# Graph network: attention layers, edge convolution, cross attention and ten-step propagation

A Trainium2 kernel in raw Bass, and a series of changes to it. Each change is traced through the code, then its result is given.

Edges are first sorted by node block, with ranks and offsets computed on the tensor, scalar and vector engines, scattered to `rows_dst` and `rows_src`, and counted into `cnt_d`, `low_d` and `far_d`. Three GAT layers, an edge layer and a cross-attention layer follow; in each, the tensor engine runs dense stages through the banks of `ps`, the scalar engine evacuates them, and `edge_pass` accumulates messages into banks 0 to 4. `S_np` counts finished tensor stages and `S_ne` counts evacuations, so one orders the other over `ps`, `xT` and `hT`. A last phase multiplies the count matrix `C` with the three-part bf16 array `U` for `K_STEPS` steps, adding the `low` part only where `flag` is set. All engines run in one block, ordered by counting semaphores written by hand.

## The inputs

The reference program's inputs, by name, type and shape:

~~~text
x: float32 [3125, 96]
src: int32 [50000]
dst: int32 [50000]
edge_attr_32: float32 [50000, 32]
L0_gnn_W: float32 [3, 96, 96]
L0_gnn_att_src: float32 [3, 4, 24]
L0_gnn_att_dst: float32 [3, 4, 24]
L0_gnn_bias: float32 [3, 96]
L1_gnn_We: float32 [32, 96]
L1_gnn_be: float32 [96]
L1_gnn_W1: float32 [96, 96]
L1_gnn_b1: float32 [96]
L1_gnn_W2: float32 [96, 96]
L1_gnn_b2: float32 [96]
L1_gnn_gamma: float32 [96]
L1_gnn_beta: float32 [96]
L2_gnn_qW: float32 [96, 96]
L2_gnn_kW: float32 [96, 96]
L2_gnn_vW: float32 [96, 96]
~~~

## The kernel

This version passes the check below. Parts that the changes do not touch are left out, as marked.

~~~python
import concourse.bass as bass
from concourse import mybir
from contextlib import ExitStack
P = 128
N, E, D, EA = 3125, 50000, 96, 32
NB = (N + P - 1) // P
NLAST = N - (NB - 1) * P
EP, EJ = 125, 400
NCH = 416
SLOTS = NCH * P
ROWS = SLOTS + 3 * EJ
NOKEY = 4095
BS, BPB = 102, 5
BIG = 1e30
NTILE = 48
KL = 4
NWL = 21
GL, H, C_H = 3, 4, 24
NP = NB * P
GR = NCH // 4
K_STEPS, ALPHA, BETA = 10, 0.1, 0.9
THETA = BETA ** K_STEPS + ALPHA * sum(BETA ** i for i in range(K_STEPS))
def build(nc, x, src, dst, attr, W, att_src, att_dst, bias, We, be, W1, b1, W2, b2, gamma, beta, qW, kW, vW, out):
    f32, i32, bf16, f16 = mybir.dt.float32, mybir.dt.int32, mybir.dt.bfloat16, mybir.dt.float16
    ALU, ACT, AX = mybir.AluOpType, mybir.ActivationFunctionType, mybir.AxisListType
    ctx = ExitStack()
    with ctx:
        pb = lambda n, s, d: ctx.enter_context(nc.psum_tensor(n, s, d))
        sem = lambda n: ctx.enter_context(nc.semaphore(n))
        at = [(nc.sbuf_base + 31) // 32 * 32]
        def sb(name, shape, dt, region=at):
            size = 1
            for s in shape[1:]:
                size *= s
            size *= {f32: 4, i32: 4, bf16: 2, f16: 2}[dt]
            t = nc.alloc_sbuf_tensor_at(name, shape, dt, offset=region[0])
            region[0] += (size + 31) // 32 * 32
            assert region[0] <= nc.sbuf_usable_end, (name, region[0])
            return t
        rows_dst = nc.dram_tensor("rows_dst", [ROWS, 2 + EA], f32)
        rows_src = nc.dram_tensor("rows_src", [ROWS, 2], f32)
        cnt_d = nc.dram_tensor("cnt_d", [NB, P, N], bf16)
        low_d = nc.dram_tensor("low_d", [NB, P, N], bf16)
        far_d = nc.dram_tensor("far_d", [NB, P, N], bf16)
# ... lines 45 to 89 left out
        S = sb("S", [P, NB * (NCH + 4)], f32, so)
# ... lines 91 to 95 left out
        X = sb("X", [P, NB, D], f32, top)
        Y = sb("Y", [P, NB, D], f32, top)
# ... lines 98 to 113 left out
        Q = (N + 3) // 4
# ... lines 115 to 119 left out
        OHB = [sb(f"OHB{k}", [P, 4, P], bf16, pa) for k in range(4)]
        OH = [sb(f"OH{k}", [P, 4, P], f32, pa) for k in range(4)]
        OHT = [sb(f"OHT{k}", [P, 4, P], f32, pa) for k in range(2)]
        M = [sb(f"M{k}", [P, 4, BS], f32, pa) for k in range(2)]
        Z = [sb(f"Z{k}", [P, 4, D], f32, pa) for k in range(2)]
        z4 = [sb(f"z4{k}", [P, 4, 3, H], f32, pa) for k in range(2)]
        G = [sb(f"G{k}", [P, 4, 2 * D], f32, pa) for k in range(4)]
        AR = [sb(f"AR{k}", [P, 4, 2 + EA], f32, pa) for k in range(4)]
        eidx = sb("eidx", [P, 4, 4], i32, pa)
        mx4 = sb("mx4", [P, 4, H], f32, pa)
        mxt = sb("mxt", [P, 2, H], f32, pa)
        mt = sb("mt", [P, NB, H], f32, pa)
        pb1 = [pa[0]]
        GT = sb("GT", [P, NB, D + H], f32, pa)
        asrow = sb("asrow", [P, H, N], f32, pa)
        GT2 = sb("GT2", [P, NB, 2 * D], f32, [pb1[0]])
        T = sb("T", [P, NB, D], f32, pb1)
        C = sb("C", [P, NB, NP], bf16, pl3)
        U = [sb(f"U{k}", [P, NB, 3, D], bf16, pl3) for k in range(2)]
        w3 = sb("w3", [P, 4, D], f32, pl3)
        low = sb("low", [P, 5, P], bf16, pl3)
        assert max(pa[0], pb1[0], pl3[0]) <= xy_at, (pa, pb1, pl3, xy_at)
        cb = [at[0]]
        srt = sb("srt", [P, NCH, 2 + EA], f32, cb)
        iotas = sb("iotas", [P, N], f16, cb)
# ... lines 145 to 152 left out
        ps = pb("ps", [P, 8, 512], f32)
        admf = adm[:, :, :].rearrange("p a b -> p (a b)")
        psf = ps[:, :, :].rearrange("p a b -> p (a b)")
        S_key, S_attr, S_fill, S_const, S_zero = sem("S_key"), sem("S_attr"), sem("S_fill"), sem("S_const"), sem("S_zero")
        S_ohk, S_rank_mm, S_rank_used, S_cnt = sem("S_ohk"), sem("S_rank_mm"), sem("S_rank_used"), sem("S_cnt")
        S_tile = sem("S_tile")
        S_row, S_pay, S_stage = sem("S_row"), sem("S_pay"), sem("S_stage")
        S_scat = [sem(f"S_scat{h}") for h in range(4)]
        S_srt, S_srt1, S_tab = sem("S_srt"), sem("S_srt1"), sem("S_tab")
        S_dve = sem("S_dve")
        S_oh2, S_cmm, S_blk, S_evc, S_ctab, S_lowb, S_cout, S_lout, S_fout = (sem(n) for n in (
            "S_oh2", "S_cmm", "S_blk", "S_evc", "S_ctab", "S_lowb", "S_cout", "S_lout", "S_fout"))
        S_x, S_w, S_wl, S_np, S_ne, S_tabw, S_ready = (sem(n) for n in ("S_x", "S_w", "S_wl", "S_np", "S_ne", "S_tabw", "S_ready"))
# ... lines 166 to 175 left out
        tab_d = nc.dram_tensor("tab_d", [NP, D + H], f32)
        x1_d = nc.dram_tensor("x1_d", [NP, D], f32)
        kv_d = nc.dram_tensor("kv_d", [NP, 2 * D], f32)
        S_tick = {e: sem("S_tick_" + e) for e in ("pool", "act", "dve", "pe", "sp")}
        def hold(eng, name, s, value):
            eng.wait_ge(s, value)
            eng.sem_inc(S_tick[name], 1)
        def acc_done(gg):
            return gg + 3
        def msg_done(gg):
            return gg + 5
        def max_done(bb, quarter):
            return bb * (4 * H) + (quarter * H + 5 * H)
        S_pl = sem("S_pl")
        block = ctx.enter_context(nc.Block())
        NF = 8
        FC = NCH // NF
        TW = 20
        NT = EJ // TW
        @block.sync
        def _(sp):
            sp.wait_ge(S_zero, 1)
            sp.dma_start(keys[0][0:EP, :], dst.rearrange("(p j) -> p j", j=EJ)).then_inc(S_key, 16)
            sp.dma_start(keys[1][0:EP, :], src.rearrange("(p j) -> p j", j=EJ)).then_inc(S_key, 16)
            view = rows_dst[0:SLOTS, :].rearrange("(p c) w -> p c w", p=P)
            views = rows_src[0:SLOTS, :].rearrange("(p c) w -> p c w", p=P)
            sp.wait_ge(S_zero, 2)
            for k in range(NF):
                sp.dma_start(view[:, k * FC:(k + 1) * FC, :], fill[:, 0:FC, :]).then_inc(S_fill, 16)
            sp.dma_start(views, srt_s[:, :, :]).then_inc(S_fill, 16)
            sp.wait_ge(S_fill, 16 * (NF + 1))
            sp.dma_start(pay_d[0:EP, :, 2:], attr.rearrange("(p j) w -> p j w", j=EJ)).then_inc(S_attr, 16)
            for h in range(4):
                sp.wait_ge(S_scat[h], 16 * 100)
            sp.wait_ge(S_row, 2)
            sp.dma_start(srt[:, :, :], view).then_inc(S_srt, 16)
            with sp.Fori(0, NB) as b:
                sp.wait_ge(S_ctab, b * 3 + 4)
                sp.dma_start(cnt_d[bass.ds(b, 1), :, :].rearrange("a p n -> p (a n)"), cnt_b[:]).then_inc(S_cout, 16)
                sp.wait_ge(S_ctab, b * 3 + 6)
                sp.dma_start(far_d[bass.ds(b, 1), :, :].rearrange("a p n -> p (a n)"), far_b[:]).then_inc(S_fout, 16)
                sp.wait_ge(S_lowb, b + 2)
                sp.dma_start(low_d[bass.ds(b, 1), :, :].rearrange("a p n -> p (a n)"), low_b[:]).then_inc(S_lout, 16)
            sp.wait_ge(S_ready, 1)
            sp.dma_start(X[0:NLAST, NB - 1, :], x[(NB - 1) * P:N, :]).then_inc(S_wl, 16)
# ... lines 221 to 234 left out
            with sp.Fori(0, GL) as l:
                sp.wait_ge(S_ne, l * NTILE + 20)
                sp.dma_start(tab_d.rearrange("(b p) w -> p b w", p=P), GT[:]).then_inc(S_tabw, 16)
                with sp.Fori(0, NB) as b:
                    for k in range(4):
                        sp.wait_ge(S_max, max_done(l * NB + b - 1, k))
                        w = min(Q, N - k * Q)
                        sp.dma_start(far[k][:, 0:w], far_d[bass.ds(b, 1), :, k * Q:k * Q + w].rearrange("a p n -> p (a n)")).then_inc(S_far[k], 16)
            sp.wait_ge(S_x, GL + 2)
            sp.dma_start(x1_d.rearrange("(b p) w -> p b w", p=P), X[:]).then_inc(S_tabw, 16)
            with sp.Fori(0, GR // 4) as it:
                for k in range(4):
                    sp.wait_ge(S_tr, GL * GR + it * 4 + (k - 3))
                    sp.dma_start(AR[k][:], view[:, bass.ds(it * 16 + 4 * k, 4), :]).then_inc(S_ar[k], 16)
            sp.wait_ge(S_ne, GL * NTILE + 21 + 7 + 25)
            sp.dma_start(kv_d.rearrange("(b p) w -> p b w", p=P), GT2[:]).then_inc(S_tabw, 16)
            sp.wait_ge(S_cz, 1)
            for b in range(NB):
                sp.dma_start(C[:, b, 0:N], cnt_d[b, :, :]).then_inc(S_C, 16)
            sp.wait_ge(S_flag, 1)
            fl = sp.value_load(flag[0:1, 0:1], min_val=0, max_val=1)
            with sp.If(fl > 0):
                with sp.Fori(0, K_STEPS) as t:
                    with sp.Fori(0, NB - 1) as m:
                        for r in range(5):
                            sp.wait_ge(S_lowu, (t * NB + m) * 5 + r + 1)
                            sp.dma_start(low[:], low_d[5 * r:5 * r + 5, :, bass.ds(m * P, P)].rearrange("b p n -> p b n")).then_inc(S_low, 16)
                    for r in range(5):
                        sp.wait_ge(S_lowu, (t * NB + NB - 1) * 5 + r + 1)
                        sp.dma_start(low[:, :, 0:NLAST], low_d[5 * r:5 * r + 5, :, (NB - 1) * P:N].rearrange("b p n -> p b n")).then_inc(S_low, 16)
            sp.end_ifs()
            sp.wait_ge(S_out, 1)
# ... lines 267 to 270 left out
        def _(pool):
# ... lines 272 to 291 left out
            for s, (pay, rows) in enumerate(((pay_d, rows_dst), (pay_s, rows_src))):
# ... lines 293 to 297 left out
                def scatter16(it, s=s, pay=pay, rows=rows):
                    for h in range(4):
                        if s or not isinstance(it, int):
                            pool.wait_ge(S_scat[h], it * 64 + 1600 * s)
                            pool.sem_inc(S_tick['pool'], 1)
                        w = 2 if s else 2 + EA
                        nc.gpsimd.tensor_copy(stage_row[:, 4 * h:4 * h + 4, 0:w], pay[:, bass.ds(it * 16 + 4 * h, 4), :])
                        nc.gpsimd.tensor_copy(stage[:, 4 * h:4 * h + 4], rowi[s][:, bass.ds(it * 16 + 4 * h, 4)]).then_inc(S_stage, 1)
                        pool.wait_ge(S_stage, it * 4 + (h + 1 + s * 100))
                        pool.sem_inc(S_tick['pool'], 1)
                        for k in range(4):
# ... lines 309 to 312 left out
                scatter16(0)
                with pool.Fori(1, EJ // 16) as it:
                    scatter16(it)
                if s == 0:
                    for h in range(4):
                        pool.wait_ge(S_scat[h], 1600)
                    pool.wait_ge(S_row, 2)
                    nc.gpsimd.memset(bigc[:], BIG)
                    nc.gpsimd.iota(iotas[:], pattern=[[1, N]], base=-(N // 2), channel_multiplier=0,
                                   allow_small_or_imprecise_dtypes=True).then_inc(S_const, 1)
            for h in range(4):
                pool.wait_ge(S_scat[h], 16 * 200)
            pool.dma_start(srt_s[:, :, :], rows_src[0:SLOTS, :].rearrange("(p c) w -> p c w", p=P)).then_inc(S_srt1, 16)
            for sm in (S_cout, S_lout, S_fout):
                pool.wait_ge(sm, 16 * NB + 16)
            pool.wait_ge(S_cmm, NCH + 4)
            pool.wait_ge(S_tab, 2)
            nc.gpsimd.memset(X[:], 0.0)
            nc.gpsimd.memset(zer[:], 0.0)
            nc.gpsimd.memset(hmask[:], 1.0).then_inc(S_pl, 1)
            pool.wait_ge(S_pl, 5)
            nc.gpsimd.affine_select(out=hmask[:], in_=hmask[:], compare_op=ALU.is_ge, fill=0.0, base=0,
                                    pattern=[[-C_H, H]], channel_multiplier=1).then_inc(S_pl, 1)
            pool.wait_ge(S_pl, 6)
            nc.gpsimd.affine_select(out=hmask[:], in_=hmask[:], compare_op=ALU.is_ge, fill=0.0, base=C_H - 1,
                                    pattern=[[C_H, H]], channel_multiplier=-1).then_inc(S_ready, 1)
            def gather_pass(p, gg0, s, table, width):
                hold(pool, "pool", S_tabw, p)
                with pool.Fori(0, GR // 4) as it:
                    for k in range(4):
                        hold(pool, "pool", S_msg, msg_done(gg0 + it * 4 + k - 4))
                        nc.gpsimd.tensor_copy(eidx[:, k, :], gidx[s][:, bass.ds(it * 16 + 4 * k, 4)]).then_inc(S_ei, 1)
                        hold(pool, "pool", S_ei, gg0 + it * 4 + k + 1)
                        for c in range(4):
                            pool.indirect_dma_start(
                                out=G[k][:, c, 0:width], out_offset=None, in_=table[:, :],
                                in_offset=bass.IndirectOffsetOnAxis(ap=eidx[:, k, c:c + 1], axis=0)).then_inc(S_gat[k], 16)
            with pool.Fori(0, GL) as l:
                gather_pass(l * 16 + 16, l * GR, 0, tab_d, D + H)
# ... lines 352 to 354 left out
        def _(act):
            for s in range(2):
                for t in range(NT):
                    tt = s * NT + t
                    act.wait_ge(S_rank_mm, tt + 1)
                    if s and t == 0:
                        act.wait_ge(S_row, 1)
                    nc.scalar.activation(cnt[:].rearrange("p (b j) -> p b j", j=EJ)[:, :, t * TW:(t + 1) * TW],
                                         ps[:, 2 + tt % 2, 0:TW * NB].rearrange("p (j b) -> p b j", b=NB), ACT.Copy).then_inc(S_cnt, 1)
            act.wait_ge(S_srt, 16)
            act.wait_ge(S_row, 2)
            act.wait_ge(S_const, 2)
            act.sem_inc(S_evc, 7)
            act.sem_inc(S_ctab, 3)
            for sm in (S_cout, S_lout, S_fout):
                act.sem_inc(sm, 16)
            with act.Fori(0, NB) as b:
# ... lines 372 to 384 left out
            def evacuate(dst, src, t):
                act.wait_ge(S_np, t + 1)
                nc.scalar.activation(dst, src, ACT.Copy).then_inc(S_ne, 1)
            def evac_turned(t0):
                for t in range(7):
                    w = min(512, NP - 512 * t)
                    evacuate(xT[:, 512 * t:512 * t + w], ps[0:D, t, 0:w], t0 + t)
            def edge_pass(kind, gg0, z0):
                rows = EA if kind == "edge" else P
                def turned(g, k):
                    act.wait_ge(S_tr, gg0 + g + 1)
                    nc.scalar.activation(OHT[k % 2][0:rows, :, :].rearrange("p c w -> p (c w)"), ps[0:rows, 5, :], ACT.Copy).then_inc(S_oht, 1)
                def widened(g, k):
                    act.wait_ge(S_oh, gg0 + g + 1)
                    nc.scalar.activation(OH[k][:], OHB[k][:], ACT.Copy).then_inc(S_ohf, 1)
                def weights(g, k):
                    if kind == "edge":
                        act.wait_ge(S_ex, gg0 + g)
                    else:
                        act.wait_ge(S_z, z0 + (g + 1) * 3)
                        act.wait_ge(S_acc, acc_done(gg0 + g - 2))
                        nc.scalar.activation(M[k % 2][:, :, D:D + H], z4[k % 2][:, :, 2, :], ACT.Exp).then_inc(S_exp, 1)
                def step(it, k, left):
                    g = it * 4 + k
                    if left >= 1:
                        weights(g + 1, k + 1)
                    if left >= 2:
                        turned(g + 2, k + 2)
                    if left >= 3:
                        widened(g + 3, (k + 3) % 4)
                for k in range(3):
                    widened(k, k)
                turned(0, 0)
                weights(0, 0)
                turned(1, 1)
                with act.Fori(0, GR // 4 - 1) as it:
                    for k in range(4):
                        step(it, k, 4)
                for k in range(4):
                    step(GR // 4 - 1, k, 3 - k)
            roots = [0]
            def root(a):
                roots[0] += 1
                act.wait_ge(S_rtq, roots[0])
                nc.scalar.activation(a, a, ACT.Sqrt).then_inc(S_rtd, 1)
# ... lines 430 to 478 left out
        def _(pe):
# ... lines 480 to 494 left out
            with pe.Fori(0, NCH // 4) as it:
                for s in range(4):
# ... lines 497 to 499 left out
                    with pe.If(r > 0):
# ... lines 501 to 503 left out
                        for k in range(7):
                            w = min(512, N - 512 * k)
                            hold(pe, "pe", S_evc, b * 7 + k + 1)
                            mm = nc.tensor.matmul(ps[:, k, 0:w], ohd[s][:], ohs[s][:, 512 * k:512 * k + w], start=True, stop=True, skip_group_check=True)
                        mm.then_inc(S_cmm, 1)
                    pe.end_ifs()
                    with pe.If(r < 1):
                        for k in range(7):
                            w = min(512, N - 512 * k)
                            mm = nc.tensor.matmul(ps[:, k, 0:w], ohd[s][:], ohs[s][:, 512 * k:512 * k + w], start=False, stop=True, skip_group_check=True)
                        mm.then_inc(S_cmm, 1)
                    pe.end_ifs()
            pe.wait_ge(S_cmm, NCH + 4)
            pe.sem_inc(S_blk, 1)
            pe.sem_inc(S_acc, 2)
            pe.sem_inc(S_lowu, 1)
            def transposes(src, t0):
                for t in range(7):
                    for b in range(4 * t, min(4 * t + 4, NB)):
                        mm = nc.tensor.matmul(ps[0:D, t, (b % 4) * P:(b % 4 + 1) * P], src[:, b, :], ident[:], start=True, stop=True)
                    mm.then_inc(S_np, 1)
            def through(weight, src, t0):
                for t in range(7):
                    w = min(512, NP - 512 * t)
                    pe.wait_ge(S_ne, t0 - 7 + t + 1)
                    nc.tensor.matmul(ps[0:D, t, 0:w], weight, src[:, 512 * t:512 * t + w], start=True, stop=True).then_inc(S_np, 1)
            def edge_pass(kind, gg0):
                s = 1 if kind == "cross" else 0
                width = {"gat": D + H, "edge": D + 1, "cross": D + H + 1}[kind]
                terms = 2 * H if kind == "gat" else D
                def turn(g, k, use):
                    pe.wait_ge(S_oh, gg0 + g + 1)
                    if kind == "edge":
                        pe.wait_ge(S_ar[k], (use + 1) * 16)
                    for c in range(4):
                        if kind == "edge":
                            mm = nc.tensor.matmul(ps[0:EA, 5, c * P:(c + 1) * P], AR[k][:, c, 2:], ident[:], start=True, stop=True)
                        else:
                            mm = nc.tensor.matmul(ps[:, 5, c * P:(c + 1) * P], OHB[k][:, c, :], identb[:], start=True, stop=True)
                    mm.then_inc(S_tr, 1)
                def offsets(g):
                    off = []
                    for c in range(2):
                        v = pe.value_load(offt[s][0:1, bass.ds(g * 2 + c, 1)], min_val=0, max_val=2 ** 22 - 1)
                        off += [(v & 2047) * 2, (v >> 11) * 2]
                    return [nc.s_assert_within(o, 0, 4 * 512 + 4 * BS, skip_runtime_bounds_check_because="offsets of the blocks of a banked array") for o in off]
                def terms_of_keys(g, k):
                    if kind != "edge":
                        off = held[k] = offsets(g)
                    if kind == "gat":
                        pe.wait_ge(S_adm, gg0 + g + 1)
                    pe.wait_ge(S_msg, msg_done(gg0 + g - 3))
                    pe.wait_ge(S_oht, gg0 + g + 1)
                    for c in range(4):
                        o = ps[:, 6 + k % 2, c * P:c * P + terms]
                        if kind == "edge":
                            mm = nc.tensor.matmul(o, OHT[k % 2][0:EA + 1, c, :], We_sb[:], start=True, stop=True)
                        else:
                            mm = nc.tensor.matmul(o, OHT[k % 2][:, c, :], admf[:, bass.ds(off[c], terms)], start=True, stop=True)
                    mm.then_inc(S_ex, 1)
                def sums(g, k):
                    off = held[k] if k and kind != "edge" else offsets(g)
                    pe.wait_ge(S_ohf, gg0 + g + 1)
                    pe.wait_ge(S_msg, msg_done(gg0 + g))
                    for c in range(4):
                        mm = nc.tensor.matmul(psf[:, bass.ds(off[c], width)], OH[k][:, c, :], M[k % 2][:, c, 0:width],
                                              start=False, stop=True, skip_group_check=True)
                    mm.then_inc(S_acc, 1)
                def step(it, k, left):
                    g = it * 4 + k
                    if left >= 1:
                        terms_of_keys(g + 1, (k + 1) % 4)
                    if left >= 2:
                        turn(g + 2, (k + 2) % 4, it + (k >= 2))
                    sums(g, k)
                held = [None] * 4
                for k in range(5):
                    nc.tensor.matmul(ps[:, k, 0:BPB * BS], zer[:, 0:P], zer[:, 0:BPB * BS], start=True, stop=True, skip_group_check=True)
                turn(0, 0, 0)
                terms_of_keys(0, 0)
                turn(1, 1, 0)
                with pe.Fori(0, GR // 4 - 1) as it:
                    for k in range(4):
                        step(it, k, 4)
                for k in range(4):
                    step(GR // 4 - 1, k, 3 - k)
            with pe.Fori(0, GL) as l:
                t0 = l * NTILE
                pe.wait_ge(S_x, l + 1)
                pe.wait_ge(S_w, l + 1)
                transposes(X, t0)
                through(wcur[:], xT, t0 + 7)
                for k in range(5):
                    pe.wait_ge(S_ne, t0 + 7 + (5 * k + 4) // 4 + 1)
                    for b in range(5):
                        bb = 5 * k + b
                        nc.tensor.matmul(ps[:, k, b * BS:b * BS + D], xT[:, bb * P:(bb + 1) * P], wcur[:], start=True, stop=True)
                        mm = nc.tensor.matmul(ps[:, k, b * BS + D:b * BS + D + H], hT[:, bb * P:(bb + 1) * P], acur[:, 0:H], start=True, stop=True)
                    mm.then_inc(S_np, 1)
                for b in range(NB):
                    mm = nc.tensor.matmul(ps[:, 5, b * H:(b + 1) * H], hT[:, b * P:(b + 1) * P], acur[:, H:2 * H], start=True, stop=True)
                mm.then_inc(S_np, 1)
                for h in range(H):
                    for t in range(7):
                        w = min(512, N - 512 * t)
                        if h:
                            pe.wait_ge(S_ne, t0 + 20 + 7 * (h - 1) + t + 1)
                        else:
                            pe.wait_ge(S_ne, t0 + (14 + t + 1 if t < 5 else 20))
                        nc.tensor.matmul(ps[:, t, 0:w], abc[:, h, :], hT[:, 512 * t:512 * t + w], start=True, stop=True).then_inc(S_np, 1)
                pe.wait_ge(S_ne, t0 + NTILE)
                edge_pass("gat", l * GR)
            pe.wait_ge(S_x, GL + 2)
            edge_pass("edge", GL * GR)
            t0 = GL * NTILE
            pe.wait_ge(S_x, GL + 3)
            pe.wait_ge(S_oht, (GL + 1) * GR)
            transposes(T, t0)
            through(W1_sb[:], xT, t0 + 7)
            through(W2_sb[:], hT, t0 + 14)
            pe.wait_ge(S_ne, t0 + 21)
            pe.wait_ge(S_one, 1)
            for b in range(NB):
                mm = nc.tensor.matmul(ps[:, b // 5, (b % 5) * D:(b % 5 + 1) * D], hT[:, b * P:(b + 1) * P], ident[0:D, 0:D], start=True, stop=True)
            mm.then_inc(S_one, 1)
            pe.wait_ge(S_x, GL + 4)
            t0 += 21
            transposes(X, t0)
            t0 += 7
            for b in range(NB):
                pe.wait_ge(S_ne, t0 - 7 + b + 1 if b < 7 else t0 + b - 6)
                nc.tensor.matmul(ps[:, b % 7, 0:3 * D], xT[:, b * P:(b + 1) * P], Wkvq[:], start=True, stop=True).then_inc(S_np, 1)
            pe.wait_ge(S_ne, t0 + NB)
            edge_pass("cross", (GL + 1) * GR)
            pe.wait_ge(S_x, GL + 5)
            nc.tensor.matmul(ps[0:1, 7, 0:P], big_hit[:, 0:1], ident[:], start=True, stop=True).then_inc(S_flag, 1)
            pe.wait_ge(S_flag, 2)
            fl = pe.value_load(flag[0:1, 0:1], min_val=0, max_val=1)
            pe.wait_ge(S_C, 16 * NB)
            def propagate(with_low):
                with pe.Fori(0, K_STEPS // 2) as t2:
                    for half in range(2):
                        t = t2 * 2 + half
                        hold(pe, "pe", S_u, (t + 1) * NB)
                        with pe.Fori(0, 5) as it:
                            for k5 in range(5):
                                m = it * 5 + k5
                                hold(pe, "pe", S_u, (t + 1) * NB + m - 4)
                                o = ps[:, k5, 0:3 * D]
                                for k in range(NB):
                                    mm = nc.tensor.matmul(o, C[:, k, bass.ds(m * P, P)], U[half][:, k, :, :].rearrange("p a d -> p (a d)"),
                                                          start=(k == 0), stop=(k == NB - 1), skip_group_check=True)
                                    if k == 0 and with_low:
                                        for r in range(5):
                                            hold(pe, "pe", S_low, ((t * NB + m) * 5 + r + 1) * 16)
                                            for q in range(5):
                                                ml = nc.tensor.matmul(o, low[:, q, :], U[half][:, 5 * r + q, :, :].rearrange("p a d -> p (a d)"),
                                                                      start=False, stop=False, skip_group_check=True)
                                            ml.then_inc(S_lowu, 1)
                                mm.then_inc(S_y3, 1)
            with pe.If(fl < 1):
                propagate(False)
            pe.end_ifs()
            with pe.If(fl > 0):
                propagate(True)
            pe.end_ifs()
        @block.vector
        def _(dve):
            n, base = [0], [0]
            def link(ins):
                n[0] += 1
                ins.then_inc(S_dve, 1)
                dve.wait_ge(S_dve, base[0] + n[0])
# ... lines 677 to 679 left out
            link(nc.vector.tensor_copy(pay_s[:, :, 1], keys[1][:]))
            dve.wait_ge(S_fill, 16 * (NF + 1))
            nc.vector.tensor_copy(pay_d[:, :, 0], keys[1][:])
            nc.vector.tensor_copy(pay_d[:, :, 1], keys[0][:]).then_inc(S_pay, 2)
            for s in range(2):
                if s:
                    dve.wait_ge(S_row, 1)
                link(nc.vector.tensor_single_scalar(hi_i[:], keys[s][:], 7, ALU.arith_shift_right))
                link(nc.vector.tensor_copy(hi[:], hi_i[:]))
                hb = hi[:].unsqueeze(2).to_broadcast([P, EJ, NB])
                nc.vector.tensor_tensor(ohk[:], hb, iotab[:].unsqueeze(1).to_broadcast([P, EJ, NB]), ALU.is_equal).then_inc(S_ohk, 1)
                for t in range(NT):
                    tt = s * NT + t
                    dve.wait_ge(S_rank_mm, tt + 1)
                    tmp = S[:, 0:TW * NB].rearrange("p (j b) -> p j b", b=NB)
                    link(nc.vector.tensor_tensor(tmp, ps[:, tt % 2, 0:TW * NB].rearrange("p (j b) -> p j b", b=NB),
                                                 ohk[:, t * TW:(t + 1) * TW, :], ALU.mult))
                    nc.vector.tensor_reduce(rank[:, t * TW:(t + 1) * TW], tmp, AX.X, ALU.add).then_inc(S_rank_used, 1)
                    dve.wait_ge(S_rank_used, tt + 1)
                dve.wait_ge(S_cnt, (s + 1) * NT)
                Sf = S[:, 0:NB * EJ]
                link(nc.vector.tensor_tensor_scan(Sf, cnt[:], cnt[:], 0.0, ALU.add, ALU.max))
                send, before, tot, chn, cend, corr, tb, tc_ = (t25[:, k, :] for k in range(8))
                link(nc.vector.tensor_copy(send, Sf.rearrange("p (b j) -> p b j", j=EJ)[:, :, EJ - 1]))
                link(nc.vector.memset(before, 0.0))
                link(nc.vector.tensor_copy(before[:, 1:NB], send[:, 0:NB - 1]))
                link(nc.vector.tensor_tensor(tot, send, before, ALU.subtract))
                link(nc.vector.tensor_copy(t25i[:], tot))
                link(nc.vector.tensor_single_scalar(t25i[:], t25i[:], 7, ALU.arith_shift_right))
                link(nc.vector.tensor_copy(chn, t25i[:]))
                link(nc.vector.tensor_scalar_add(chn, chn, 1.0))
                link(nc.vector.tensor_tensor_scan(cend, chn, chn, 0.0, ALU.add, ALU.max))
                link(nc.vector.tensor_tensor(corr, cend, chn, ALU.subtract))
                link(nc.vector.scalar_tensor_tensor(corr, corr, float(P), before, ALU.mult, ALU.subtract))
                link(nc.vector.tensor_tensor(cnt[:], Sf, cnt[:], ALU.subtract))
                cv = cnt[:].rearrange("p (b j) -> p b j", j=EJ)
                link(nc.vector.tensor_tensor(cv, cv, corr.unsqueeze(2).to_broadcast([P, NB, EJ]), ALU.add))
                sv = Sf.rearrange("p (j b) -> p j b", b=NB)
                link(nc.vector.tensor_tensor(sv, cv.rearrange("p b j -> p j b"), ohk[:], ALU.mult))
                link(nc.vector.tensor_reduce(pos[:], sv, AX.X, ALU.add))
                link(nc.vector.tensor_tensor(pos[:], pos[:], rank[:], ALU.add))
                link(nc.vector.tensor_copy(posi[:], pos[:]))
                link(nc.vector.tensor_single_scalar(hi_i[:], posi[:], 7, ALU.arith_shift_right))
                link(nc.vector.tensor_copy(rank[:], hi_i[:]))
                link(nc.vector.scalar_tensor_tensor(pos[:], rank[:], -float(P), pos[:], ALU.mult, ALU.add))
                link(nc.vector.scalar_tensor_tensor(pos[:], pos[:], float(NCH), rank[:], ALU.mult, ALU.add))
                link(nc.vector.scalar_tensor_tensor(rank[:], hi[:], float(NB), trash[:], ALU.is_ge, ALU.mult))
                link(nc.vector.scalar_tensor_tensor(pos[:], hi[:], float(NB), pos[:], ALU.is_lt, ALU.mult))
                link(nc.vector.tensor_tensor(pos[:], pos[:], rank[:], ALU.add))
                NC4 = NCH + 4
                bv = S[:, :].rearrange("p (c b) -> p c b", b=NB)
                link(nc.vector.tensor_tensor(bv, cend.unsqueeze(1).to_broadcast([P, NC4, NB]),
                                             iotac[:].unsqueeze(2).to_broadcast([P, NC4, NB]), ALU.is_le))
                link(nc.vector.tensor_reduce(blk[s][:], bv, AX.X, ALU.add))
                link(nc.vector.tensor_scalar_min(blk[s][:], blk[s][:], float(NB - 1)))
                offf = S[:, 0:NC4]
# ... lines 736 to 750 left out
                    link(nc.vector.memset(lowat[:], 0))
                    link(nc.vector.tensor_copy(lowat[:, 1:NCH], S[:, 1:NCH]))
                    link(nc.vector.tensor_scalar(lastb[:, 0:GR], blk[0][:, 0:NCH].rearrange("p (g c) -> p c g", c=4)[:, 3, :], 4.0, None, ALU.mult))
                    link(nc.vector.tensor_tensor(lastb[:, 0:GR], lastb[:, 0:GR], lead[:], ALU.is_gt))
                    link(nc.vector.tensor_reduce(lastb[:, GR:GR + 1], lastb[:, 0:GR], AX.X, ALU.max))
                    link(nc.vector.tensor_copy(early[:, 0:1], lastb[:, GR:GR + 1]))
                nc.vector.tensor_copy(rowi[s][:], pos[:]).then_inc(S_row, 1)
            dve.wait_ge(S_srt, 16)
            def tables(s, rows):
                nc.vector.tensor_copy(gidx[s][:], rows[:, :, 0])
                link(nc.vector.memset(krel[s][:], float(NOKEY)))
                link(nc.vector.tensor_copy(krel[s][:, 0:NCH], rows[:, :, 1]))
                nc.vector.scalar_tensor_tensor(krel[s][:], blk[s][:], -float(P), krel[s][:], ALU.mult, ALU.add).then_inc(S_tab, 1)
                dve.wait_ge(S_tab, s + 1)
                link(nc.vector.tensor_copy(krelb[s][:], krel[s][:, 0:NCH]))
# ... lines 766 to 771 left out
            def low_part(b):
                dve.wait_ge(S_ctab, b * 3 + 6)
                dve.wait_ge(S_lout, b * 16 + 16)
                nc.vector.tensor_tensor(low_b[:], cnt32[:], cnt_b[:], ALU.subtract)
                dve.wait_ge(S_lowb, b + 1)
                nc.vector.tensor_tensor(csq[:], csq[:], sq1[:], ALU.max).then_inc(S_lowb, 1)
            with dve.Fori(0, NCH // 4) as it:
                for s in range(4):
# ... lines 780 to 804 left out
            def one_hots(s, g, k):
                kr = krelb[s][:, bass.ds(g * 4, 4)].unsqueeze(2).to_broadcast([P, 4, P])
                nc.vector.tensor_tensor(OHB[k][:], iota128b[:].unsqueeze(1).to_broadcast([P, 4, P]), kr, ALU.is_equal).then_inc(S_oh, 1)
# ... lines 808 to 825 left out
            def block_max(b, bb):
                for k in range(4):
                    max_quarter(b, bb, k)
# ... lines 829 to 850 left out
                def messages(g, k):
                    m = M[k % 2]
                    if kind == "edge":
                        dve.wait_ge(S_acc, acc_done(gg0 + g - 2))
                        dve.wait_ge(S_z, z0 + g + 1)
                        nc.vector.tensor_scalar(m[:, :, 0:D], Z[k % 2][:], 0.0, None, ALU.max).then_inc(S_msg, 1)
                    else:
                        heads = m[:, :, D:D + H].unsqueeze(3).to_broadcast([P, 4, H, C_H])
                        v = G[k][:, :, 0:D] if kind == "gat" else G[k][:, :, D:2 * D]
                        dve.wait_ge(S_exp, e0 + g + 1)
                        nc.vector.tensor_tensor(m[:, :, 0:D].rearrange("p c (h d) -> p c h d", h=H),
                                                v.rearrange("p c (h d) -> p c h d", h=H), heads, ALU.mult).then_inc(S_msg, 1)
# ... lines 863 to 903 left out
            def banked(t):
                return t.rearrange("p (k b) w -> p k b w", b=BPB)
            roots = [0]
            def inv_sqrt(a):
                roots[0] += 1
                dve.sem_inc(S_rtq, 1)
                dve.wait_ge(S_rtd, roots[0])
                link(nc.vector.reciprocal(a, a))
            def normalise():
                link(nc.vector.tensor_reduce(ld[0][:], T[:], AX.X, ALU.add))
                link(nc.vector.tensor_scalar(ld[0][:], ld[0][:], 1.0 / D, None, ALU.mult))
                link(nc.vector.tensor_tensor(T[:], T[:], ld[0][:].unsqueeze(2).to_broadcast([P, NB, D]), ALU.subtract))
                link(nc.vector.tensor_tensor(X[:], T[:], T[:], ALU.mult))
                link(nc.vector.tensor_reduce(ld[1][:], X[:], AX.X, ALU.add))
                link(nc.vector.tensor_scalar(ld[1][:], ld[1][:], 1.0 / D, 1e-5, ALU.mult, ALU.add))
                inv_sqrt(ld[1][:])
                nc.vector.tensor_tensor(X[:], T[:], ld[1][:].unsqueeze(2).to_broadcast([P, NB, D]), ALU.mult).then_inc(S_x, 1)
# ... lines 921 to 948 left out
            nc.vector.tensor_tensor(banked(T[:]), banked(X[:]), acc[:, :, :, 0:D], ALU.add).then_inc(S_x, 1)
            dve.wait_ge(S_ne, GL * NTILE + 21)
            hn = xT[:, 0:N]
            link(nc.vector.tensor_reduce(col[:, 4:5], hn, AX.X, ALU.add))
# ... lines 953 to 959 left out
            link(nc.vector.tensor_scalar(hn, hn, col[:, 5:6], col[:, 3:4], ALU.mult, ALU.add))
            nc.vector.tensor_scalar(hT[:, 0:N], hn, 0.0, None, ALU.max).then_inc(S_one, 1)
            dve.wait_ge(S_one, 2)
            link(nc.vector.tensor_tensor(banked(T[:]), banked(X[:]), ps[:, 0:5, 0:BPB * D].rearrange("p k (b w) -> p k b w", w=D), ALU.add))
            normalise()
            dve.wait_ge(S_x, GL + 4)
            edge_pass("cross", (GL + 1) * GR, (GL + 1) * (GR // 4), (GL * 3 + 1) * GR, GL * GR)
            link(nc.vector.tensor_scalar(rdeg[:].rearrange("p (k b) -> p k b", b=BPB), acc[:, :, :, D + H], 1.0, None, ALU.max))
            inv_sqrt(rdeg[:])
            link(nc.vector.tensor_scalar(banked(mt[:]), acc[:, :, :, D:D + H], 1e-8, None, ALU.add))
            link(nc.vector.reciprocal(mt[:], mt[:]))
            for k in range(5):
                last = nc.vector.tensor_tensor(
                    T[:, 5 * k:5 * k + 5, :].rearrange("p b (h d) -> p b h d", h=H), acc[:, k, :, 0:D].rearrange("p b (h d) -> p b h d", h=H),
# ... lines 974 to 979 left out
            dve.wait_ge(S_x, GL + 5)
            dve.wait_ge(S_flag, 1)
            link(nc.vector.tensor_reduce(big_hit[0:1, 1:2], ps[0:1, 7, 0:P], AX.X, ALU.max))
            link(nc.vector.tensor_scalar(big_hit[0:1, 2:3], big_hit[0:1, 1:2], 256.0 ** 2, None, ALU.is_ge))
            nc.vector.tensor_copy(flag[0:1, 0:1], big_hit[0:1, 2:3]).then_inc(S_flag, 1)
            link(nc.vector.tensor_scalar(ld[2][:], rdeg[:], BETA, None, ALU.mult))
            nc.vector.memset(low[:], 0.0)
            nc.vector.memset(C[:, :, N - 1:NP], 0.0).then_inc(S_cz, 1)
            link(nc.vector.tensor_tensor(Y[:], X[:], cdeg[:].unsqueeze(2).to_broadcast([P, NB, D]), ALU.mult))
            link(nc.vector.tensor_copy(U[0][:, :, 0, :], Y[:]))
            link(nc.vector.tensor_tensor(Y[:], Y[:], U[0][:, :, 0, :], ALU.subtract))
            link(nc.vector.tensor_copy(U[0][:, :, 1, :], Y[:]))
            link(nc.vector.tensor_tensor(U[0][:, :, 2, :], Y[:], U[0][:, :, 1, :], ALU.subtract))
            nc.vector.tensor_scalar(Y[:], X[:], ALPHA, None, ALU.mult).then_inc(S_u, NB)
            dve.wait_ge(S_u, NB)
            with dve.Fori(0, K_STEPS // 2) as t2:
                for half in range(2):
                    t = t2 * 2 + half
                    un = U[1 - half]
                    with dve.Fori(0, 5) as it:
                        for k in range(5):
# ... lines 1001 to 1003 left out
                            w = [w3[:, q, :].unsqueeze(1) for q in range(4)]
                            dve.wait_ge(S_y3, t * NB + b + 1)
                            nc.vector.tensor_reduce(w3[:, 0, :], ps[:, k, 0:3 * D].rearrange("p (a d) -> p d a", d=D), AX.X, ALU.add).then_inc(S_st, 1)
                            dve.wait_ge(S_st, c6 + 1)
# ... lines 1008 to 1024 left out
_INS = ["x", "src", "dst", "edge_attr_32", "L0_gnn_W", "L0_gnn_att_src", "L0_gnn_att_dst", "L0_gnn_bias", "L1_gnn_We", "L1_gnn_be",
        "L1_gnn_W1", "L1_gnn_b1", "L1_gnn_W2", "L1_gnn_b2", "L1_gnn_gamma", "L1_gnn_beta", "L2_gnn_qW", "L2_gnn_kW", "L2_gnn_vW"]
def kernel(**inputs):
# ... lines 1028 to 1033 left out
    for name in _INS:
        a = _np.ascontiguousarray(inputs[name])
        arrays[f"in_{name}_dram"] = a
        args.append(nc.dram_tensor(f"in_{name}_dram", a.shape, _mybir.dt.from_np(a.dtype), kind="ExternalInput").ap())
    args.append(nc.dram_tensor("out_0_dram", (N, D), _mybir.dt.float32, kind="ExternalOutput").ap())
# ... lines 1039 to 1042 left out
~~~

## The check

Each version is built for the chip and then run in the instruction-level simulator with its race detector on. The run must end, and the outputs must be finite and agree with the reference within bounds. A version can fail by a data race (a PSUM bank conflict among them), a semaphore race, a deadlock, NaN or inf, wrong values, a read of memory that it has not written, or a refusal by the build. The simulator fills memory that was never written with NaN and refuses most reads of bytes that still belong to an earlier tile.

## Change 1, to the kernel above

~~~diff
--- before.py
+++ after.py
@@ -128,14 +128,17 @@
         eidx = sb("eidx", [P, 4, 4], i32, pa)
         mx4 = sb("mx4", [P, 4, H], f32, pa)
         mxt = sb("mxt", [P, 2, H], f32, pa)
-        mt = sb("mt", [P, NB, H], f32, pa)
         pb1 = [pa[0]]
         GT = sb("GT", [P, NB, D + H], f32, pa)
         asrow = sb("asrow", [P, H, N], f32, pa)
         GT2 = sb("GT2", [P, NB, 2 * D], f32, [pb1[0]])
-        T = sb("T", [P, NB, D], f32, pb1)
+        gt2_end = pb1[0] + 4 * NB * 2 * D
         C = sb("C", [P, NB, NP], bf16, pl3)
-        U = [sb(f"U{k}", [P, NB, 3, D], bf16, pl3) for k in range(2)]
+        U = [sb("U0", [P, NB, 3, D], bf16, pl3)]
+        assert pl3[0] >= gt2_end
+        T = sb("T", [P, NB, D], f32, [pl3[0]])
+        U.append(sb("U1", [P, NB, 3, D], bf16, pl3))
+        mt = sb("mt", [P, NB, H], f32, [pl3[0]])
         w3 = sb("w3", [P, 4, D], f32, pl3)
         low = sb("low", [P, 5, P], bf16, pl3)
         assert max(pa[0], pb1[0], pl3[0]) <= xy_at, (pa, pb1, pl3, xy_at)
@@ -964,6 +967,7 @@
             normalise()
             dve.wait_ge(S_x, GL + 4)
             edge_pass("cross", (GL + 1) * GR, (GL + 1) * (GR // 4), (GL * 3 + 1) * GR, GL * GR)
+            nc.vector.memset(C[:, :, N - 1:NP], 0.0).then_inc(S_cz, 1)
             link(nc.vector.tensor_scalar(rdeg[:].rearrange("p (k b) -> p k b", b=BPB), acc[:, :, :, D + H], 1.0, None, ALU.max))
             inv_sqrt(rdeg[:])
             link(nc.vector.tensor_scalar(banked(mt[:]), acc[:, :, :, D:D + H], 1e-8, None, ALU.add))
@@ -983,8 +987,7 @@
             link(nc.vector.tensor_scalar(big_hit[0:1, 2:3], big_hit[0:1, 1:2], 256.0 ** 2, None, ALU.is_ge))
             nc.vector.tensor_copy(flag[0:1, 0:1], big_hit[0:1, 2:3]).then_inc(S_flag, 1)
             link(nc.vector.tensor_scalar(ld[2][:], rdeg[:], BETA, None, ALU.mult))
-            nc.vector.memset(low[:], 0.0)
-            nc.vector.memset(C[:, :, N - 1:NP], 0.0).then_inc(S_cz, 1)
+            link(nc.vector.memset(low[:], 0.0))
             link(nc.vector.tensor_tensor(Y[:], X[:], cdeg[:].unsqueeze(2).to_broadcast([P, NB, D]), ALU.mult))
             link(nc.vector.tensor_copy(U[0][:, :, 0, :], Y[:]))
             link(nc.vector.tensor_tensor(Y[:], Y[:], U[0][:, :, 0, :], ALU.subtract))
~~~

The change moves `T` and `mt` in SBUF to lie over `U1` and over the start of `w3`, and moves the memset of `C` that raises `S_cz` to just after the cross edge pass. Two things are to be checked: whether every buffer under `C` is dead when the memset and `cnt_d` loads write it, and whether `sp`'s `value_load` of `flag` follows the vector engine's write of it.

`T` is now placed in `pl3` behind `C` and `U[0]`, with `assert pl3[0] >= gt2_end` before it, and takes 9600 of the 14400 bytes of `U1`. `mt` lies behind `U1`. The vector engine's writes to `T` and `mt` that follow the moved memset therefore fall outside `C`. The printed lines show no conflict there, and the second place decides.

`S_flag` is raised twice. The first count comes from the tensor engine's matmul into `ps[0:1, 7, 0:P]`. The vector engine waits for that count, runs a `link`ed reduce and a `link`ed compare, and only then writes `flag[0:1, 0:1]` and adds the second.

`sp` waits for `S_cz` at 1 and `S_flag` at 1. The memset that raises `S_cz` used to stand after the write of `flag`, so `S_cz` carried the order. It now stands before it, and `S_flag` at 1 shows only that the matmul is done. One increment releases both engines: `sp` loads `flag` while the vector engine still has two instructions to finish before the write. No other printed line writes `flag`, so the load reads memory that was never written.

Verdict: it reads memory that it has not written, or goes out of bounds.

Result: the version read memory that it had not written, or went out of bounds.

~~~text
RuntimeError: Attempt to read data for sbuf tensor flag_57 (id: 14) accessed memory that's uninitialized
~~~

## Change 2, to the kernel above

~~~diff
--- before.py
+++ after.py
@@ -631,7 +631,7 @@
             transposes(X, t0)
             t0 += 7
             for b in range(NB):
-                pe.wait_ge(S_ne, t0 - 7 + b + 1 if b < 7 else t0 + b - 6)
+                pe.wait_ge(S_ne, t0 + max(0, b - 6))
                 nc.tensor.matmul(ps[:, b % 7, 0:3 * D], xT[:, b * P:(b + 1) * P], Wkvq[:], start=True, stop=True).then_inc(S_np, 1)
             pe.wait_ge(S_ne, t0 + NB)
             edge_pass("cross", (GL + 1) * GR)
@@ -640,33 +640,28 @@
             pe.wait_ge(S_flag, 2)
             fl = pe.value_load(flag[0:1, 0:1], min_val=0, max_val=1)
             pe.wait_ge(S_C, 16 * NB)
-            def propagate(with_low):
-                with pe.Fori(0, K_STEPS // 2) as t2:
-                    for half in range(2):
-                        t = t2 * 2 + half
-                        hold(pe, "pe", S_u, (t + 1) * NB)
-                        with pe.Fori(0, 5) as it:
-                            for k5 in range(5):
-                                m = it * 5 + k5
-                                hold(pe, "pe", S_u, (t + 1) * NB + m - 4)
-                                o = ps[:, k5, 0:3 * D]
-                                for k in range(NB):
-                                    mm = nc.tensor.matmul(o, C[:, k, bass.ds(m * P, P)], U[half][:, k, :, :].rearrange("p a d -> p (a d)"),
-                                                          start=(k == 0), stop=(k == NB - 1), skip_group_check=True)
-                                    if k == 0 and with_low:
+            with pe.Fori(0, K_STEPS // 2) as t2:
+                for half in range(2):
+                    t = t2 * 2 + half
+                    with pe.Fori(0, 5) as it:
+                        for k5 in range(5):
+                            m = it * 5 + k5
+                            hold(pe, "pe", S_u, (t + 1) * NB)
+                            hold(pe, "pe", S_u, (t + 1) * NB + m - 4)
+                            o = ps[:, k5, 0:3 * D]
+                            for k in range(NB):
+                                mm = nc.tensor.matmul(o, C[:, k, bass.ds(m * P, P)], U[half][:, k, :, :].rearrange("p a d -> p (a d)"),
+                                                      start=(k == 0), stop=(k == NB - 1), skip_group_check=True)
+                                if k == 0:
+                                    with pe.If(fl > 0):
                                         for r in range(5):
                                             hold(pe, "pe", S_low, ((t * NB + m) * 5 + r + 1) * 16)
                                             for q in range(5):
                                                 ml = nc.tensor.matmul(o, low[:, q, :], U[half][:, 5 * r + q, :, :].rearrange("p a d -> p (a d)"),
                                                                       start=False, stop=False, skip_group_check=True)
                                             ml.then_inc(S_lowu, 1)
-                                mm.then_inc(S_y3, 1)
-            with pe.If(fl < 1):
-                propagate(False)
-            pe.end_ifs()
-            with pe.If(fl > 0):
-                propagate(True)
-            pe.end_ifs()
+                                    pe.end_ifs()
+                            mm.then_inc(S_y3, 1)
         @block.vector
         def _(dve):
             n, base = [0], [0]
~~~

The change rewrites the `S_ne` wait before the `Wkvq` matmuls and merges the two copies of `propagate` into one loop nest with `pe.If(fl > 0)` around the `low` matmuls. Two things are to be checked: whether each `Wkvq` matmul waits for evacuation of its `xT` block and its bank, and whether each accumulation into `o` stays complete and ordered on both outcomes of the branch.

When the loop starts, `t0 += 7` has run, so `t0` counts the seven evacuations of `transposes(X, t0)`. For `b` from 0 to 6, `max(0, b - 6)` is 0, so all seven are awaited: `xT` holds its 3200 columns and banks 0 to 6 are read out. For `b` from 7 to 24 the wait `t0 + b - 6` counts the evacuation of block `b - 7`, the last user of bank `b % 7`. The first place holds.

Each `o` begins with the `k == 0` matmul, `start=True`. With `fl` at 1, 25 `low` matmuls with `start=False, stop=False` follow, then `k` from 1 to 24; with `fl` at 0 those 24 follow directly. The Trainium skill, "TensorE: Matmul & The Clock Gate", states that matmuls start and complete in program order. The `low` matmuls are bound to `ml`, so `mm.then_inc(S_y3, 1)` sits on `k` = 24 on both outcomes.

Both `S_u` holds precede each `o`. `S_lowu` starts at 1 and gains one per `r`, matching `sp`'s `(t * NB + m) * 5 + r + 1`, and each load adds 16 to `S_low`. The second place holds.

Verdict: it passes the check.

Result: the version passed the check.

## Change 3, on top of change 2

~~~diff
--- before.py
+++ after.py
@@ -522,11 +522,12 @@
                     for b in range(4 * t, min(4 * t + 4, NB)):
                         mm = nc.tensor.matmul(ps[0:D, t, (b % 4) * P:(b % 4 + 1) * P], src[:, b, :], ident[:], start=True, stop=True)
                     mm.then_inc(S_np, 1)
+                pe.wait_ge(S_ne, t0 + 7)
             def through(weight, src, t0):
                 for t in range(7):
                     w = min(512, NP - 512 * t)
-                    pe.wait_ge(S_ne, t0 - 7 + t + 1)
                     nc.tensor.matmul(ps[0:D, t, 0:w], weight, src[:, 512 * t:512 * t + w], start=True, stop=True).then_inc(S_np, 1)
+                pe.wait_ge(S_ne, t0 + 7)
             def edge_pass(kind, gg0):
                 s = 1 if kind == "cross" else 0
                 width = {"gat": D + H, "edge": D + 1, "cross": D + H + 1}[kind]
@@ -594,7 +595,6 @@
                 transposes(X, t0)
                 through(wcur[:], xT, t0 + 7)
                 for k in range(5):
-                    pe.wait_ge(S_ne, t0 + 7 + (5 * k + 4) // 4 + 1)
                     for b in range(5):
                         bb = 5 * k + b
                         nc.tensor.matmul(ps[:, k, b * BS:b * BS + D], xT[:, bb * P:(bb + 1) * P], wcur[:], start=True, stop=True)
@@ -606,10 +606,7 @@
                 for h in range(H):
                     for t in range(7):
                         w = min(512, N - 512 * t)
-                        if h:
-                            pe.wait_ge(S_ne, t0 + 20 + 7 * (h - 1) + t + 1)
-                        else:
-                            pe.wait_ge(S_ne, t0 + (14 + t + 1 if t < 5 else 20))
+                        pe.wait_ge(S_ne, t0 + (20 if h == 0 else 20 + 7 * (h - 1) + t + 1))
                         nc.tensor.matmul(ps[:, t, 0:w], abc[:, h, :], hT[:, 512 * t:512 * t + w], start=True, stop=True).then_inc(S_np, 1)
                 pe.wait_ge(S_ne, t0 + NTILE)
                 edge_pass("gat", l * GR)
@@ -621,7 +618,6 @@
             transposes(T, t0)
             through(W1_sb[:], xT, t0 + 7)
             through(W2_sb[:], hT, t0 + 14)
-            pe.wait_ge(S_ne, t0 + 21)
             pe.wait_ge(S_one, 1)
             for b in range(NB):
                 mm = nc.tensor.matmul(ps[:, b // 5, (b % 5) * D:(b % 5 + 1) * D], hT[:, b * P:(b + 1) * P], ident[0:D, 0:D], start=True, stop=True)
~~~

The change puts one `S_ne` wait at the end of `transposes` and of `through`, drops the waits inside `through` and after its calls, and makes the first head wait for `t0 + 20`. Two things are to be checked: whether every bank of `ps` is evacuated before the next stage overwrites it, and whether every count awaited on `S_ne` can be reached without a later matmul.

`transposes` writes banks 0 to 6 and adds seven to `S_np`; each `evacuate` waits for `S_np` at `t + 1` and adds one to `S_ne`. At the new `pe.wait_ge(S_ne, t0 + 7)` no eighth count exists on `S_np`, so the value means that all seven banks are read out. `through` then reuses them and ends on its own `t0 + 7`. In a GAT layer that is 14 above the layer's `t0`, and the removed wait `t0 + 7 + (5 * k + 4) // 4 + 1` asked for at most 14. The five-bank group and bank 5 add six counts, so 20 before the first head covers banks 0 to 5, and bank 6 was free at 14. Later heads keep their per-bank wait. After `through(W2_sb[:], hT, t0 + 14)` the end wait is 21, the value dropped. Every bank is evacuated in time.

Counts issued on `S_np` before each wait are 7, 14, 7 + 7 + 5 + 1 = 20, and 21. Head `h` at bank `t` awaits `20 + 7 * (h - 1) + t + 1` with `20 + 7 * h + t` issued. No wait needs a matmul behind it.

Verdict: it passes the check.

Result: the version passed the check.

## Change 4, to the kernel above

~~~diff
--- before.py
+++ after.py
@@ -631,7 +631,7 @@
             transposes(X, t0)
             t0 += 7
             for b in range(NB):
-                pe.wait_ge(S_ne, t0 - 7 + b + 1 if b < 7 else t0 + b - 6)
+                pe.wait_ge(S_ne, t0 - 7 + b // 4 + 1 if b < 7 else t0 + b - 6)
                 nc.tensor.matmul(ps[:, b % 7, 0:3 * D], xT[:, b * P:(b + 1) * P], Wkvq[:], start=True, stop=True).then_inc(S_np, 1)
             pe.wait_ge(S_ne, t0 + NB)
             edge_pass("cross", (GL + 1) * GR)
~~~

The change lowers the `S_ne` count awaited before the first seven `Wkvq` matmuls from one evacuation per block to one per four blocks. Two things are to be checked: whether the `xT` columns of block `b` are written before its matmul reads them, and whether bank `b % 7` of `ps` has been evacuated of its transposes before that matmul writes it.

`evac_turned` copies bank `t` into `xT[:, 512 * t:512 * t + w]`, four blocks to a bank. Block `b` therefore lies in piece `b // 4`. For `b` from 0 to 3 the new count is one evacuation past `t0 - 7`, which writes piece 0; for 4 to 6 it is two, which adds piece 1. From `b` = 7 the count lies above `t0`, beyond all seven pieces. Each matmul finds its columns of `xT`, so the first place holds.

The matmul of block `b` writes `ps[:, b % 7, 0:3 * D]`. At `b` = 1 that is bank 1, which holds the transposes of blocks 4 to 7. The scalar engine reads bank 1 in its second evacuation, but `1 // 4 + 1` asks for only one, the read of bank 0. Nothing else orders the tensor engine behind the second.

The write covers partitions 0 to 127 and the read 0 to 95, so three quadrants are shared. The Trainium skill, "PSUM — Partial Sum Buffer", states that two engines on one bank and quadrant at once collide, with no arbitration. The version races on bank 1 of `ps`.

Verdict: it fails with a data race.

Result: the version failed with a data race.

~~~text
PsumBankConflict: PSUM bank conflict (core 0): PE WRITE(ps) and the earlier Activation READ(ps) both use PSUM bank 1, partitions 0-31, and nothing orders them: the earlier instruction is Activation instruction #1617 and engine PE is only synchronized with Activation instructions through #1616. Two engines may not access one 2048-byte PSUM bank within the same 32-partition quadrant at the same time, reads included and whether or not their bytes overlap (here partitions 0-95 on Activation and 0-127 on PE): the bank is one single-ported RAM per partition and the hardware does not arbitrate. On trn2 the NEFF runs to completion and NRT reports TRAINIUM_NC_ERROR_TYPE_PSUM_COLLISION (NRT_EXEC_COMPLETED_WITH_ERR, code 1004), a colliding read can return corrupted data and a colliding Activation or DVE write is mostly dropped; measured for every pairing of a PE write, an Activation read or write and a DVE read or write in one block, clean across quadrants and across banks. Order the two with a semaphore wait, or put them on different banks. (neuron-cc's scheduler fences such pairs, in a pass concourse does not run; Tile serializes the accesses to each PSUM bank.)
[cut]
~~~

## Change 5, to the kernel above

~~~diff
--- before.py
+++ after.py
@@ -522,11 +522,12 @@
                     for b in range(4 * t, min(4 * t + 4, NB)):
                         mm = nc.tensor.matmul(ps[0:D, t, (b % 4) * P:(b % 4 + 1) * P], src[:, b, :], ident[:], start=True, stop=True)
                     mm.then_inc(S_np, 1)
+                pe.wait_ge(S_ne, t0 + 7)
             def through(weight, src, t0):
                 for t in range(7):
                     w = min(512, NP - 512 * t)
-                    pe.wait_ge(S_ne, t0 - 7 + t + 1)
                     nc.tensor.matmul(ps[0:D, t, 0:w], weight, src[:, 512 * t:512 * t + w], start=True, stop=True).then_inc(S_np, 1)
+                pe.wait_ge(S_ne, t0 + 7)
             def edge_pass(kind, gg0):
                 s = 1 if kind == "cross" else 0
                 width = {"gat": D + H, "edge": D + 1, "cross": D + H + 1}[kind]
@@ -631,7 +632,7 @@
             transposes(X, t0)
             t0 += 7
             for b in range(NB):
-                pe.wait_ge(S_ne, t0 - 7 + b + 1 if b < 7 else t0 + b - 6)
+                pe.wait_ge(S_ne, t0 - 7 + b // 4 + 1 if b < 7 else t0 + b - 6)
                 nc.tensor.matmul(ps[:, b % 7, 0:3 * D], xT[:, b * P:(b + 1) * P], Wkvq[:], start=True, stop=True).then_inc(S_np, 1)
             pe.wait_ge(S_ne, t0 + NB)
             edge_pass("cross", (GL + 1) * GR)
~~~

The change replaces the per-bank waits in `through` with one `S_ne` wait at the end of `transposes` and of `through`, and lowers the count awaited before the first seven `Wkvq` matmuls. Two things are to be checked: whether each `through` call finds its input written and its banks evacuated, and whether banks 0 to 6 of `ps` are evacuated before the `Wkvq` matmuls write them.

There are three calls of `through`. Those with `wcur` and `W1_sb` follow a `transposes` call, whose seven counts on `S_np` are all that exist when the tensor engine stands at `pe.wait_ge(S_ne, t0 + 7)`. That value means seven finished evacuations: `xT` is complete and banks 0 to 6 are read out. The call with `W2_sb` follows the one with `W1_sb`, whose end wait comes to 14 evacuations past the stage's `t0`. The removed per-bank waits `t0 - 7 + t + 1` reached that same total only at `t` = 6, so each is covered before the first matmul. The first place holds.

Before the `Wkvq` matmuls, `transposes(X, t0)` ends by waiting for `t0 + 7`, and then `t0 += 7` makes that value the new `t0`. The lowered counts for `b` from 0 to 6 are `t0 - 6` for blocks 0 to 3 and `t0 - 5` for 4 to 6, both already passed. Banks 0 to 6 are thus empty before `b` = 0. From `b` = 7 the wait `t0 + b - 6` counts the evacuation of block `b - 7`, the previous user of bank `b % 7`. The second place holds.

Verdict: it passes the check.

Result: the version passed the check.

## Change 6, to the kernel above

~~~diff
--- before.py
+++ after.py
@@ -594,7 +594,6 @@
                 transposes(X, t0)
                 through(wcur[:], xT, t0 + 7)
                 for k in range(5):
-                    pe.wait_ge(S_ne, t0 + 7 + (5 * k + 4) // 4 + 1)
                     for b in range(5):
                         bb = 5 * k + b
                         nc.tensor.matmul(ps[:, k, b * BS:b * BS + D], xT[:, bb * P:(bb + 1) * P], wcur[:], start=True, stop=True)
@@ -606,10 +605,7 @@
                 for h in range(H):
                     for t in range(7):
                         w = min(512, N - 512 * t)
-                        if h:
-                            pe.wait_ge(S_ne, t0 + 20 + 7 * (h - 1) + t + 1)
-                        else:
-                            pe.wait_ge(S_ne, t0 + (14 + t + 1 if t < 5 else 20))
+                        pe.wait_ge(S_ne, t0 + (20 if h == 0 else 20 + 7 * (h - 1) + t + 1))
                         nc.tensor.matmul(ps[:, t, 0:w], abc[:, h, :], hT[:, 512 * t:512 * t + w], start=True, stop=True).then_inc(S_np, 1)
                 pe.wait_ge(S_ne, t0 + NTILE)
                 edge_pass("gat", l * GR)
@@ -621,7 +617,6 @@
             transposes(T, t0)
             through(W1_sb[:], xT, t0 + 7)
             through(W2_sb[:], hT, t0 + 14)
-            pe.wait_ge(S_ne, t0 + 21)
             pe.wait_ge(S_one, 1)
             for b in range(NB):
                 mm = nc.tensor.matmul(ps[:, b // 5, (b % 5) * D:(b % 5 + 1) * D], hT[:, b * P:(b + 1) * P], ident[0:D, 0:D], start=True, stop=True)
~~~

The change removes the `S_ne` waits before the five-bank `wcur` and `acur` matmuls and after `through(W2_sb[:], hT, t0 + 14)`, and makes the first head wait for `t0 + 20`. Two things are to be checked: whether the results of `through` are evacuated from `ps` before later matmuls overwrite them, and whether `hT` is fully written before the matmuls that read it.

In a GAT layer, `through(wcur[:], xT, t0 + 7)` writes banks 0 to 6 and brings `S_np` to `t0 + 14`. Its last own wait, at `t` = 6, is for seven evacuations past the layer's `t0`, those of `transposes`. Evacuations 8 to 14 may still be owed. With the wait gone, the next matmuls write `ps[:, 0, ...]`, the five blocks of `k` = 0.

The eighth evacuation reads bank 0 over partitions 0 to 95 and needs only `S_np` at `t0 + 8`, which the first `through` matmul supplied. The seventh releases the tensor engine, and the scalar engine goes straight on to the eighth. Write and read of bank 0 are unordered, which the Trainium skill, "PSUM — Partial Sum Buffer", names a collision. This is a data race, and the result of `through` can be overwritten before it is read.

The `acur` matmuls read `hT` with no wait on evacuations 8 to 14, a second fault. The eighth evacuation, which reads bank 0 and writes `hT`, meets both. After `through(W2_sb[:], hT, t0 + 14)` the dropped wait is covered: the vector engine waits for `GL * NTILE + 21` before raising `S_one`.

Verdict: it fails with a data race.

Result: the version failed with a data race.

~~~text
PsumBankConflict: PSUM bank conflict (core 0): Activation READ(ps) and the earlier PE WRITE(ps) both use PSUM bank 0, partitions 0-31, and nothing orders them: the earlier instruction is PE instruction #3028 and engine Activation is only synchronized with PE instructions through #3018. Two engines may not access one 2048-byte PSUM bank within the same 32-partition quadrant at the same time, reads included and whether or not their bytes overlap (here partitions 0-127 on PE and 0-95 on Activation): the bank is one single-ported RAM per partition and the hardware does not arbitrate. On trn2 the NEFF runs to completion and NRT reports TRAINIUM_NC_ERROR_TYPE_PSUM_COLLISION (NRT_EXEC_COMPLETED_WITH_ERR, code 1004), a colliding read can return corrupted data and a colliding Activation or DVE write is mostly dropped; measured for every pairing of a PE write, an Activation read or write and a DVE read or write in one block, clean across quadrants and across banks. Order the two with a semaphore wait, or put them on different banks. (neuron-cc's scheduler fences such pairs, in a pass concourse does not run; Tile serializes the accesses to each PSUM bank.)
[cut]
~~~
